# A change to a kernel

A Trainium2 kernel in Tile. Each change is traced through the code before it is run; then its result is given, and at the end why.

## The inputs

From the reference program:

~~~python
kernel_name = 'mk_gnn_resnorm_d4_gnn_r8_89de73'
~~~

The reference program's inputs, by name, type and shape:

~~~text
x: float32 [12500, 64]
src: int32 [200000]
dst: int32 [200000]
edge_type_33: int32 [200000]
edge_weight1: float32 [200000, 1]
L0_gnn_relation_emb: float32 [32, 64]
L1_gnn_msg_W: float32 [2, 64, 129]
L1_gnn_msg_b: float32 [2, 64]
L1_gnn_gru_Wih: float32 [2, 192, 64]
L1_gnn_gru_bih: float32 [2, 192]
L1_gnn_gru_Whh: float32 [2, 192, 64]
L1_gnn_gru_bhh: float32 [2, 192]
L2_gnn_W1_l: float32 [64, 16]
L2_gnn_b1: float32 [16]
L2_gnn_W1_r: float32 [64, 16]
L2_gnn_W2_l: float32 [16, 64]
L2_gnn_b2: float32 [64]
L2_gnn_W2_r: float32 [16, 64]
L3_gnn_W1_l: float32 [128, 64]
L3_gnn_b1: float32 [128]
L3_gnn_W1_r: float32 [128, 64]
L3_gnn_W2_l: float32 [64, 128]
L3_gnn_b2: float32 [64]
L3_gnn_W2_r: float32 [64, 128]
~~~

## The kernel

This version passes the check below. Parts that the changes do not touch are left out, as marked.

~~~python
from contextlib import ExitStack
import numpy as np
import concourse.bass as bass
import concourse.tile as tile
from concourse import mybir
from concourse.bass import ds
from concourse.masks import make_identity
from concourse._compat import with_exitstack
F32 = mybir.dt.float32
BF16 = mybir.dt.bfloat16
I32 = mybir.dt.int32
I16 = mybir.dt.int16
# ... lines 13 to 19 left out
P = 128
N = 12500
E = 200000
D = 64
NB = (N + P - 1) // P
# ... lines 25 to 28 left out
G = 7
# ... lines 30 to 43 left out
GN = 2 * P
NG = NB // 2
# ... lines 46 to 51 left out
HG = 7
# ... lines 53 to 62 left out
def general(ctx: ExitStack, tc: tile.TileContext, ins, out: bass.AP):
    nc = tc.nc
    vec, act, pool, pe = nc.vector, nc.scalar, nc.gpsimd, nc.tensor
    tt, ts, stt, copy = vec.tensor_tensor, vec.tensor_scalar, vec.scalar_tensor_tensor, vec.tensor_copy
    const = ctx.enter_context(tc.tile_pool(name="const", bufs=1))
    dram = ctx.enter_context(tc.tile_pool(name="dram", bufs=1, space=DRAM))
# ... lines 69 to 94 left out
    nc.sync.dma_start(out=t2_b, in_=ins["t2_b"].to_broadcast([P, D]))
# ... lines 96 to 99 left out
    with ExitStack() as st:
# ... lines 101 to 105 left out
        before = sp.tile([P, P], F32, name="before")
# ... lines 107 to 125 left out
        for key, other, meta, w, blk in (("src", "dst", meta_s, 4, blk_s), ("dst", "src", meta_d, 2, blk_d)):
# ... lines 127 to 160 left out
            tt(ge, tile_no.unsqueeze(2).to_broadcast([VP, VJ, NB]),
               end[:VP].unsqueeze(1).to_broadcast([VP, VJ, NB]), OP.is_ge)
# ... lines 163 to 167 left out
            slot = sp.tile([EP, EJ], F32, name="slot")
# ... lines 169 to 182 left out
            with tc.For_i(0, EJ, SCAT) as j:
# ... lines 184 to 188 left out
                for c in range(SCAT):
# ... lines 190 to 194 left out
                    done.append(s)
    keep = ctx.enter_context(tc.tile_pool(name="keep", bufs=1))
# ... lines 197 to 222 left out
    def gather(o, table, ix):
        pool.indirect_dma_start(out=o, out_offset=None, in_=table[:, :],
                                in_offset=bass.IndirectOffsetOnAxis(ap=ix, axis=0))
    def one_hot(o, col, width):
        n = col.shape[1]
        tt(o, iota_n[:, :width].unsqueeze(1).to_broadcast([P, n, width]),
           col.unsqueeze(2).to_broadcast([P, n, width]), OP.is_equal)
# ... lines 230 to 237 left out
    def add_to_blocks(ps, bt, v0, w):
        vals = blocks_of(bt, v0, DVE)
        for k in range(G):
            s = acc[:, ds(vals[k] * w, w)]
            i = tt(s, s, ps[:, k * w : (k + 1) * w], OP.add)
        used[DVE].append(i)
    def sum_rows(table, w, meta, mw, blk):
        vec.memset(acc[:, : NB * w], 0.0)
        with ExitStack() as st:
            wp = st.enter_context(tc.tile_pool(name="sum_w", bufs=4))
            pp = st.enter_context(tc.tile_pool(name="sum_p", bufs=4, space=PSUM))
            with tc.For_i(0, NT, TI) as i:
                used.clear()
                mt, bt, ix = load_tiles(wp, meta, mw, blk, i)
                for v0 in range(0, TI, G):
                    gt = wp.tile([P, G, w], F32, name="gt")
                    for k in range(G):
                        gather(gt[:, k, :], table, ix[:, v0 + k : v0 + k + 1])
                    oh = wp.tile([P, G, P], F32, name="oh")
                    one_hot(oh, mt[:, v0 : v0 + G, 1], P)
                    ps = pp.tile([P, G * w], F32, name="ps")
                    for k in range(G):
                        pe.matmul(ps[:, k * w : (k + 1) * w], oh[:, k, :], gt[:, k, :], start=True, stop=True)
                    add_to_blocks(ps, bt, v0, w)
    def layer_norm(cp, o, y):
# ... lines 263 to 266 left out
        tt(y, y, s.unsqueeze(2).to_broadcast([P, n, D]), OP.subtract)
# ... lines 268 to 273 left out
        tt(o, y, v.unsqueeze(2).to_broadcast([P, n, D]), OP.mult)
# ... lines 275 to 310 left out
    def edge_coefficients(cp, T, HS, RS, dots):
# ... lines 312 to 314 left out
        def both(a):
            return a.unsqueeze(1).to_broadcast([P, 2, SB])
# ... lines 317 to 464 left out
    def hyper_hop(table):
        w = D + 2
        vec.memset(acc, 0.0)
        with ExitStack() as st:
            wp = st.enter_context(tc.tile_pool(name="hop_w", bufs=2))
            cp = st.enter_context(tc.tile_pool(name="hop_c", bufs=1))
            pp = st.enter_context(tc.tile_pool(name="hop_p", bufs=1, space=PSUM))
            with tc.For_i(0, NT, TI) as i:
                used.clear()
                mt, bt, ix = load_tiles(wp, meta_s, 4, blk_s, i)
                for s0 in range(0, TI, SB):
                    T = wp.tile([P, SB, D + 2], F32, name="T")
                    HS = wp.tile([P, SB, HW], F32, name="HS")
                    RS = wp.tile([P, SB, D + 2], F32, name="RS")
# ... lines 479 to 481 left out
                    for g0 in range(0, SB, G):
                        v0, gs = s0 + g0, slice(g0, g0 + G)
                        for k in range(G):
                            gather(T[:, g0 + k, :], table, ix[:, v0 + k : v0 + k + 1])
# ... lines 486 to 505 left out
                        used[PE].append(m)
# ... lines 507 to 513 left out
                    for g0 in range(0, SB, G):
                        v0, gs = s0 + g0, slice(g0, g0 + G)
                        def wide(c):
                            return c[:, gs].unsqueeze(2).to_broadcast([P, G, D])
# ... lines 518 to 529 left out
                        ps = pp.tile([P, G * w], F32, name="ps", bufs=2)
                        for k in range(G):
                            pe.matmul(ps[:, k * w : (k + 1) * w], oh[:, g0 + k, :], msg[:, k, :],
                                      start=True, stop=True)
                        add_to_blocks(ps, bt, v0, w)
    for hop in range(2):
        hyper_hop(hyper_nodes())
        av = acc_of(D + 2)
        with tc.tile_pool(name="c1", bufs=2) as cp:
# ... lines 539 to 541 left out
            for c, cs in chunks():
                e = H[:, cs, 0:D]
                tt(e, av[:, cs, 0:D], d[:, cs].unsqueeze(2).to_broadcast([P, CH, D]), OP.mult)
# ... lines 545 to 551 left out
                tt(e, e, s.unsqueeze(2).to_broadcast([P, CH, D]), OP.mult)
# ... lines 553 to 563 left out
    for r in range(2):
# ... lines 565 to 569 left out
        with ExitStack() as st:
            wp = st.enter_context(tc.tile_pool(name="gru_w", bufs=2))
            pp = st.enter_context(tc.tile_pool(name="gru_p", bufs=1, space=PSUM))
            for b0, n in groups():
# ... lines 574 to 576 left out
                tt(u[:, :n, D:], cur[:, bs, 0:D], cur[:, bs, D + 1 : D + 2].to_broadcast([P, n, D]), OP.mult)
# ... lines 578 to 589 left out
                at = wp.tile([D + 1, GB, P], F32, name="at")
# ... lines 591 to 613 left out
    with ExitStack() as l2:
# ... lines 615 to 618 left out
        with ExitStack() as st:
            wp = st.enter_context(tc.tile_pool(name="s1_w", bufs=2))
            pp = st.enter_context(tc.tile_pool(name="s1_p", bufs=2, space=PSUM))
# ... lines 622 to 627 left out
                py = pp.tile([P, GB, 32], F32, name="py")
# ... lines 629 to 639 left out
        tt(h16, av[:, :, 0:16], dinv.unsqueeze(2).to_broadcast([P, NB, 16]), OP.mult)
# ... lines 641 to 646 left out
        tt(hc[:, :, 0:16], acc_of(16), dinv.unsqueeze(2).to_broadcast([P, NB, 16]), OP.mult)
        with ExitStack() as st:
            wp = st.enter_context(tc.tile_pool(name="s2_w", bufs=2))
            pp = st.enter_context(tc.tile_pool(name="s2_p", bufs=2, space=PSUM))
# ... lines 651 to 656 left out
                py = pp.tile([P, GB, D], F32, name="py")
# ... lines 658 to 667 left out
    with ExitStack() as st:
        wp = st.enter_context(tc.tile_pool(name="t_w", bufs=2))
        pp = st.enter_context(tc.tile_pool(name="t_p", bufs=2, space=PSUM))
        for b0, n in groups():
            bs = slice(b0, b0 + n)
            m = wp.tile([P, GB, D], F32, name="m")
            tt(m[:, :n, :], av[:, bs, :], dinv[:, bs].unsqueeze(2).to_broadcast([P, n, D]), OP.mult)
# ... lines 675 to 694 left out
            tt(H[:, bs, 0:D], pq[:, :n, D:], t2_b.unsqueeze(1).to_broadcast([P, n, D]), OP.add)
    sum_rows(table, D, meta_d, 2, blk_d)
    with tc.tile_pool(name="c3", bufs=2) as cp:
        for c, cs in chunks():
            t = cp.tile([P, CH, D], F32, name="t")
            tt(t, av[:, cs, :], dinv[:, cs].unsqueeze(2).to_broadcast([P, CH, D]), OP.mult)
# ... lines 701 to 717 left out
def fast(ctx: ExitStack, tc: tile.TileContext, ins, out: bass.AP, flag):
    nc = tc.nc
    vec, act, pool, pe = nc.vector, nc.scalar, nc.gpsimd, nc.tensor
    tt, ts, stt, copy = vec.tensor_tensor, vec.tensor_scalar, vec.scalar_tensor_tensor, vec.tensor_copy
    const = ctx.enter_context(tc.tile_pool(name="const", bufs=1))
    dram = ctx.enter_context(tc.tile_pool(name="dram", bufs=1, space=DRAM))
# ... lines 724 to 734 left out
    slc = const.tile([P, NG, NG], F16, name="slc")
# ... lines 736 to 738 left out
    d_rows = dram.tile([NG, NG, P], F16, name="d_rows")
    s_rows = dram.tile([NG, NG, P], F16, name="s_rows")
    l_code = dram.tile([EP * EJ], F32, name="l_code")
    l_pay = dram.tile([NPAY, EP * EJ], BF16, name="l_pay")
    with ExitStack() as st:
        sp = st.enter_context(tc.tile_pool(name="sort", bufs=1))
        begin = sp.tile([1, NG], I32, name="begin")
        with ExitStack() as pre:
            sw = pre.enter_context(tc.tile_pool(name="list", bufs=1))
# ... lines 748 to 762 left out
            at = sw.tile([1, NG], F32, name="at")
# ... lines 764 to 772 left out
            for f, k in ((0, "src"), (1, "dst")):
                lo = sw.tile([EP, EJ], I32, name=f"lo{f}")
                ts(lo, keys[k], GN - 1, None, OP.bitwise_and)
# ... lines 776 to 784 left out
        pp = st.enter_context(tc.tile_pool(name="bk_p", bufs=1, space=PSUM))
# ... lines 786 to 804 left out
        dlc = fixed("dlc", [P, NG, NG], F16)
# ... lines 806 to 808 left out
        for b in range(NG):
# ... lines 810 to 817 left out
            tt(og, iota_a, ga.unsqueeze(1).to_broadcast([P, GA, WC]), OP.is_equal)
# ... lines 819 to 836 left out
            while n > 1:
# ... lines 838 to 846 left out
            act.copy(rk, rank.unsqueeze(2).to_broadcast([P, WC, P]))
            lane = wp.tile([P, WC, P], BF16, name="lane")
            tt(lane, iota_l.unsqueeze(1).to_broadcast([P, WC, P]), rk, OP.is_equal)
            v = wp.tile([P, NPAY, NG, WC], BF16, name="v")
            vr = v.rearrange("p f a c -> p (f a) c")
            for f in range(NPAY):
                tt(v[:, f], og[:, 0:NG, :], pay[:, f, :].unsqueeze(1).to_broadcast([P, NG, WC]), OP.mult)
            po = pp.tile([P, 3, P], F32, name="po", bufs=2)
            for c in range(WC):
                for i, r in enumerate((0, 2 * NG, NPAY * NG - P)):
# ... lines 857 to 871 left out
            act.activation(slc[:, :, b], tr[:, 0, :], AF.Copy, bias=-1.0)
            act.activation(dlc[:, b, :], tr[:, 1, :], AF.Copy, bias=-1.0)
            act.copy(ws[:, :, k], tr[:, 2, :])
            if k == IG - 1:
                bs = slice(b + 1 - IG, b + 1)
                nc.sync.dma_start(out=wgt[:, :, bs], in_=ws)
                for i, r in enumerate((hr[:NG], hr[NG:], yr)):
                    nc.sync.dma_start(out=hop_rows[:, b // IG, i, :, :], in_=r)
                nc.sync.dma_start(out=d_rows[:, bs, :], in_=hr[NG:])
                nc.sync.dma_start(out=s_rows[bs, :, :].rearrange("b a p -> a b p"), in_=hr[:NG])
        nc.sync.dma_start(out=d_cols, in_=dlc)
# ... lines 883 to 913 left out
    def layer_norm(cp, o, y):
# ... lines 915 to 918 left out
        tt(y, y, s.unsqueeze(2).to_broadcast([P, n, D]), OP.subtract)
# ... lines 920 to 925 left out
        tt(o, y, v.unsqueeze(2).to_broadcast([P, n, D]), OP.mult)
# ... lines 927 to 931 left out
    hk = hops.enter_context(tc.tile_pool(name="hop_k", bufs=1))
    HE = slice(3, 3 + D)
    iota_r = hk.tile([P, GN, HG], F16, name="iota_r")
    pool.iota(iota_r, pattern=[[1, GN], [0, HG]], base=0, channel_multiplier=0, allow_small_or_imprecise_dtypes=True)
# ... lines 936 to 958 left out
        for at, by in ((NREL, NREL), (2 * NREL, NREL), (3 * NREL, 1000)):
# ... lines 960 to 962 left out
    def hyper_nodes(res):
        table = dram.tile([NP, TW], F32, name="tab_h", bufs=2)
        heads = dram.tile([NP, 3 * RW], BF16, name="heads", bufs=2)
        with tc.tile_pool(name="hn", bufs=2) as cp:
            H = cp.tile([P, NB, HN], F32, name="H", bufs=1)
            for c, cs in chunks():
                t = cp.tile([P, CH, D], F32, name="t")
                if res is None:
# ... lines 971 to 1004 left out
    def mean_direction(cp, o, t, cs):
        tt(o, t, dinv[:, cs].unsqueeze(2).to_broadcast([P, CH, D]), OP.mult)
# ... lines 1007 to 1013 left out
        tt(o, o, s.unsqueeze(2).to_broadcast([P, CH, D]), OP.mult)
    def in_order(todo):
        def part(a):
            return a.tensor.name, a.offset, a.offset + sum((n - 1) * s for s, n in a.ap[1:])
        def meet(xs, ys):
            return any(p[0] == q[0] and p[1] <= q[2] and q[1] <= p[2] for p in map(part, xs) for q in map(part, ys))
# ... lines 1020 to 1026 left out
        at, res = {}, []
        while len(res) < n:
# ... lines 1029 to 1032 left out
            res.append(todo[j][0:2])
        return res
    def edge_coefficients(cp, nn, hc, hd, t_tr):
# ... lines 1036 to 1038 left out
        def both(a):
            return a.unsqueeze(1).to_broadcast([P, 2, HT])
        def wait():
            todo.append([])
        def later(do, on_act=False):
            def record(out, *args, **kw):
                ins = [a for a in args if isinstance(a, bass.AP)]
                todo[-1].append((lambda: do(out, *args, **kw), on_act, [out], ins))
            return record
        tt, ts, stt = later(vec.tensor_tensor), later(vec.tensor_scalar), later(vec.scalar_tensor_tensor)
# ... lines 1049 to 1180 left out
    by_edge = dram.tile([NG * NS, P, GN, HG], BF16, name="by_edge")
    def hyper_hop(heads, extra, res, first):
        w = 3 * D + extra
        n_all = NG * NS
        with ExitStack() as st:
            wp = st.enter_context(tc.tile_pool(name="hop_w", bufs=2))
            cp = st.enter_context(tc.tile_pool(name="hop_c", bufs=1))
            pp = st.enter_context(tc.tile_pool(name="hop_p", bufs=2, space=PSUM))
            st.enter_context(tc.manual_schedule(engines={PE, DVE, mybir.EngineType.Activation, mybir.EngineType.Pool}))
            head, T, HS, RS, cols, coef, wx, mx, ps, gen, pm, oh = ({} for _ in range(12))
            def front(n):
                k, g = divmod(n, NS)
                if g == 0:
                    head[k] = wp.tile([P, 2, 3 * RW], BF16, name="hx")
                    nc.sync.dma_start(out=head[k], in_=rows(heads)[:, 2 * k : 2 * k + 2, :])
                    if extra:
                        wk = wp.tile([P, NG], F32, name="wk")
                        nc.sync.dma_start(out=wk, in_=wgt[:, k, :])
                        wx[k] = wp.tile([P, NG, 4], BF16, name="wx", bufs=4)
                        pool.tensor_copy(wx[k][:, :, 0], wk)
                        pool.tensor_tensor(wk, wk, wx[k][:, :, 0], OP.subtract)
                        pool.tensor_copy(wx[k][:, :, 1], wk)
                        pool.tensor_tensor(wx[k][:, :, 2], wk, wx[k][:, :, 1], OP.subtract)
                        pool.memset(wx[k][:, :, 3], 1.0)
                o = wp.tile([P, 5, HG, P], BF16, name="o", bufs=2 if first else 3)
                if first:
                    row = wp.tile([P, 3, HG, P], F16, name="row")
                    nc.sync.dma_start(out=row, in_=hop_rows[k : k + 1, g].rearrange(
                        "a f b p -> a (f b p)").to_broadcast([P, 3 * HG * P]))
                    ts(o[:, 0:2], row[:, 0:2], iota_p[:, 0:1], None, OP.is_equal)
                    ts(o[:, 2:4], row[:, 0:2], iota_p[:, 1:2], None, OP.is_equal)
                    ts(o[:, 4], row[:, 2], iota_f, None, OP.is_equal)
# ... lines 1213 to 1239 left out
            def dots(n):
                k, g = divmod(n, NS)
# ... lines 1242 to 1254 left out
                for i, o in enumerate((hd[:, 0, s], hd[:, 1, s], t_tr[:, s])):
                    vec.tensor_reduce(o, q[:, i], AX.X, OP.add)
                    yield
            def weigh_tails(n):
                k, g = divmod(n, NS)
                c = coef[k][1][:, g * HG : (g + 1) * HG].unsqueeze(2).to_broadcast([P, HG, D])
                tt(T[n][:, :, 3:], T[n][:, :, 3:], c, OP.mult)
                yield
            def weigh(n, rels):
                k, g = divmod(n, NS)
# ... lines 1265 to 1267 left out
            def add(n):
                pm[n] = pp.tile([P, HG, D], F32, name="pm")
                for i, x in enumerate((HS[n][:, :, 0:D], RS[n][:, :, 3:], T[n][:, :, 3:])):
# ... lines 1271 to 1279 left out
            def onehots(n):
                k, g = divmod(n, NS)
                s = slice(g * HG, (g + 1) * HG)
                if extra:
                    pool.tensor_copy(mx[n][:, :, 3 * D :], wx[k][:, s, :])
                oh[n] = wp.tile([P, GN, HG], BF16, name="oh", bufs=2 if first else 3)
                if first:
                    tt(oh[n], iota_r, slc[:, k, s].unsqueeze(1).to_broadcast([P, GN, HG]), OP.is_equal)
# ... lines 1288 to 1291 left out
            def scatter(n):
                k, g = divmod(n, NS)
                if g == 0:
                    ps[k] = pp.tile([P, 2, w], F32, name="ps", bufs=1)
                for t in range(HG):
                    for q in range(2):
                        pe.matmul(ps[k][:, q, :], oh[n][:, q * P : (q + 1) * P, t], mx[n][:, t, :],
                                  start=g + t + q == 0, stop=g * HG + t == HT - 1, skip_group_check=True)
                del mx[n], pm[n], oh[n]
            def finish(k):
                parts = wp.tile([P, 2, w], F32, name="parts", bufs=1)
                act.copy(parts, ps[k])
# ... lines 1304 to 1310 left out
                if extra:
# ... lines 1312 to 1318 left out
            def phases(k, waits, limit):
                todo, c = gen[k]
                n = 0
                while todo and n < limit:
                    if not todo[0]:
                        todo.pop(0)
# ... lines 1325 to 1331 left out
                    do, on_act = todo[0].pop(0)
                    if on_act:
                        behind.append(do)
# ... lines 1335 to 1344 left out
            for s in range(n_all + lag_m + 3):
# ... lines 1346 to 1348 left out
                def more():
                    if fr is not None:
                        next(fr, None)
# ... lines 1352 to 1355 left out
                if has(lag_w):
                    bulk.append(weigh_tails(s - lag_w))
                if has(lag_m):
                    bulk.append(onehots(s - lag_m))
                if has(lag_d):
                    bulk.append(dots(s - lag_d))
                if has(lag_m + 2) and (s - lag_m - 2) % NS == NS - 1:
                    bulk.append(finish((s - lag_m - 2) // NS))
                bulk = chain(*bulk)
                k, g = divmod(s - lag_d - NS, NS)
                if 0 <= k < NG and g < len(PLAN):
                    if g == 0:
                        gen[k] = edge_coefficients(cp, *cols[k])
                    for _ in phases(k, *PLAN[g]):
                        next(bulk, None)
                for _ in bulk:
                    pass
                more()
                if has(lag_m):
                    less(s - lag_m, 0)
                if has(lag_w):
                    weigh(s - lag_w, 0)
                if has(lag_m):
                    part(s - lag_m, 1)
                more()
                if has(lag_m):
                    less(s - lag_m, 1)
                if has(lag_w):
                    weigh(s - lag_w, 1)
                if has(lag_m):
                    part(s - lag_m, 2)
                for do in behind:
                    do()
                more()
                if has(lag_m + 1):
                    scatter(s - lag_m - 1)
                if has(lag_w):
                    add(s - lag_w)
            assert not (gen or pm or mx or HS)
    res = None
    for hop in range(2):
        table, heads = hyper_nodes(res)
        res = dram.tile([NP, D], F32, name="res", bufs=2)
        hyper_hop(heads, 0 if hop else 4, res, hop == 0)
        if hop == 0:
            ts(dinv, wc[:, :, 1], 1.0, None, OP.max)
            vec.reciprocal(dinv, dinv)
    hops.close()
    keep = ctx.enter_context(tc.tile_pool(name="keep", bufs=1))
    def weights(name, shape):
        t = keep.tile(shape, F32, name=f"w_{name}")
        nc.sync.dma_start(out=t, in_=ins[name])
        return t
    msg_e = keep.tile([P, 2, D], F32, name="msg_e")
    nc.sync.dma_start(out=msg_e, in_=ins["msg_e"].rearrange("t k f -> k t f"))
    msg_n = keep.tile([XW, 2, D], F32, name="msg_n")
    nc.sync.dma_start(out=msg_n, in_=ins["msg_n"].rearrange("t k f -> k t f"))
    gru_i = keep.tile([D + 1, 2, 3 * D], F32, name="gru_i")
    nc.sync.dma_start(out=gru_i, in_=ins["gru_i"].rearrange("t k f -> k t f"))
    gru_h = keep.tile([XW, 2, 3 * D], F32, name="gru_h")
    nc.sync.dma_start(out=gru_h, in_=ins["gru_h"].rearrange("t k f -> k t f"))
    s1_w = weights("s1", [XW, 32])
    s2_w = weights("s2", [33, D])
    t1_l = weights("t1_l", [D, P])
    t1_r = weights("t1_r", [XW, P])
    t2_w = weights("t2", [P, 2 * D])
    t2_b = keep.tile([P, D], F32, name="t2_b")
    nc.sync.dma_start(out=t2_b, in_=ins["t2_b"].to_broadcast([P, D]))
    X = keep.tile([P, NB, XW], F32, name="X")
    H = keep.tile([P, NB, XW], F32, name="H")
    hc, xr = H[:, :, 0:33], H[:, :, 33:49]
    tabs = [keep.tile([P, NB, 3 * D], BF16, name=f"xs{i}") for i in range(2)]
    at_t = [keep.tile([D + 1, 2, P], F32, name=f"at{i}") for i in range(2)]
    for t in at_t:
        vec.memset(t[D : D + 1], 1.0)
    PG = 2 * HG
    iota_r = keep.tile([P, GN, PG], F16, name="iota_r")
    pool.iota(iota_r, pattern=[[1, GN], [0, PG]], base=0, channel_multiplier=0, allow_small_or_imprecise_dtypes=True)
    dlc = keep.tile([P, NG, NG], F16, name="dlc")
    nc.sync.dma_start(out=dlc, in_=d_cols)
    with tc.tile_pool(name="c1", bufs=2) as cp:
        for c, cs in chunks():
            t = cp.tile([P, CH, D], F32, name="t")
            load_x(t, c)
            e1 = cp.tile([P, CH, D], F32, name="e1")
            nc.sync.dma_start(out=e1, in_=rows(table)[:, cs, 3:])
            r = cp.tile([P, CH, D], F32, name="r")
            nc.sync.dma_start(out=r, in_=rows(res)[:, cs, :])
            e = cp.tile([P, CH, D], F32, name="e")
            mean_direction(cp, e, r, cs)
            stt(e, e1, 0.5, e, OP.mult, OP.add)
            stt(e, t, 0.25, e, OP.mult, OP.add)
            tt(t, t, e, OP.add)
            layer_norm(cp, X[:, cs, 0:D], t)
            split(cp, tabs[0][:, cs, :], X[:, cs, 0:D], D)
    copy(X[:, :, D : D + 2], wc)
    vec.memset(X[:, :, D + 2 : XW], 1.0)
    copy(H[:, :, D:XW], X[:, :, D:XW])
# ... lines 1454 to 1526 stand in the diff
            scatter(*pend.pop(0))
    def total(o, ps, w):
        vec.tensor_reduce(o, ps[:, :, 0 : 3 * w].rearrange("p h (i d) -> p h d i", i=3), AX.X, OP.add)
        yield
    def norm(o, y):
        s = wp.tile([P, 2], F32, name="n_s")
        vec.tensor_reduce(s, y, AX.X, OP.add)
        yield
        ts(s, s, 1.0 / D, None, OP.mult)
        yield
        tt(y, y, s.unsqueeze(2).to_broadcast([P, 2, D]), OP.subtract)
        yield
        q = wp.tile([P, 2, D], F32, name="n_q")
        act.activation(q, y, AF.Square)
        yield
        v = wp.tile([P, 2], F32, name="n_v")
        vec.tensor_reduce(v, q, AX.X, OP.add)
        yield
        act.activation(v, v, AF.Sqrt, bias=eps, scale=1.0 / D)
        yield
        vec.reciprocal(v, v)
        yield
        tt(o, y, v.unsqueeze(2).to_broadcast([P, 2, D]), OP.mult)
        yield
    def parts_of(o, x, w):
        act.copy(o[:, :, 0:w], x)
        yield
        r = wp.tile([P, 2, D], F32, name="sp_r")[:, :, :w]
        tt(r, x, o[:, :, 0:w], OP.subtract)
        yield
        act.copy(o[:, :, w : 2 * w], r)
        yield
        tt(o[:, :, 2 * w : 3 * w], r, o[:, :, w : 2 * w], OP.subtract)
        yield
    def pair(k):
        return slice(2 * k, 2 * k + 2)
    def mean(o, t, k):
        tt(o, t, dinv[:, pair(k)].unsqueeze(2).to_broadcast([P, 2, t.shape[2]]), OP.mult)
    def gru_node(r):
        cur = X if r == 0 else H
        def node(k, ps):
            bs = pair(k)
            u = wp.tile([P, 2, 2 * D], F32, name="u")
            yield from total(u[:, :, 0:D], ps, D)
            tt(u[:, :, D:], cur[:, bs, 0:D], cur[:, bs, D + 1 : D + 2].to_broadcast([P, 2, D]), OP.mult)
            yield
            pu = bank("n0", 1, [P, 4, P])
            for b in range(2):
                pe.transpose(pu[:, b, :], u[:, b, :], ident)
                pe.transpose(pu[:XW, 2 + b, :], cur[:, 2 * k + b, 0:XW], ident)
            yield
            ut = wp.tile([P, 2, P], F32, name="fa")
            act.copy(ut, pu[:, 0:2, :])
            vt = wp.tile([P, 2, P], F32, name="fb")[:XW]
            act.copy(vt, pu[:XW, 2:4, :])
            yield
            pa = bank("n1", 1, [D, 2, P])
            pe.matmul(pa, msg_e[:, r, :], ut, start=True, stop=False)
            pe.matmul(pa, msg_n[:, r, :], vt, start=False, stop=True)
            yield
            at = at_t[k % 2]
            act.copy(at[:D], pa)
            yield
            pg = bank("n2", 1, [P, 2, 4 * D])
            for b in range(2):
                pe.matmul(pg[:, b, 0 : 2 * D], at[:, b, :], gru_i[:, r, 0 : 2 * D], start=True, stop=False)
                pe.matmul(pg[:, b, 0 : 2 * D], vt[:, b, :], gru_h[:, r, 0 : 2 * D], start=False, stop=True)
                pe.matmul(pg[:, b, 2 * D : 3 * D], at[:, b, :], gru_i[:, r, 2 * D :], start=True, stop=True)
                pe.matmul(pg[:, b, 3 * D :], vt[:, b, :], gru_h[:, r, 2 * D :], start=True, stop=True)
                yield
            rz = wp.tile([P, 2, 2 * D], F32, name="rz")
            act.activation(rz, pg[:, :, 0 : 2 * D], AF.Sigmoid)
            yield
            c = wp.tile([P, 2, D], F32, name="c")
            tt(c, rz[:, :, 0:D], pg[:, :, 3 * D :], OP.mult)
            yield
            tt(c, c, pg[:, :, 2 * D : 3 * D], OP.add)
            yield
            act.activation(c, c, AF.Tanh)
            yield
# ... lines 1607 to 1611 left out
            if r == 0:
                tt(H[:, bs, 0:D], y, c, OP.add)
                yield
                yield from parts_of(tabs[1][:, bs, :], H[:, bs, 0:D], D)
# ... lines 1616 to 1621 left out
            pv = bank("n0", 1, [P, 2, P])
# ... lines 1623 to 1628 left out
            py = bank("n1", 1, [P, 2, 32])
# ... lines 1630 to 1636 left out
            vec.memset(tabs[0][:, bs, 48:49], 1.0)
            yield from parts_of(tabs[0][:, bs, :], hc[:, bs, 0:16], 16)
        return node
    def first_mean(k, ps):
        bs = pair(k)
        d = dinv[:, bs]
        ts(d, ps[:, :, 48], 1.0, None, OP.max)
        yield
        vec.reciprocal(d, d)
        t = wp.tile([P, 2, 16], F32, name="m16")
        yield from total(t, ps, 16)
        mean(t, t, k)
        yield
        tt(t, t, xr[:, bs, :], OP.add)
        yield
        h16 = hc[:, bs, 16:32]
        vec.tensor_relu(h16, t)
        yield
        yield from parts_of(tabs[1][:, bs, :], h16, 16)
    def second_mean(k, ps):
        bs = pair(k)
        t = wp.tile([P, 2, 16], F32, name="m16")
        yield from total(t, ps, 16)
        mean(hc[:, bs, 0:16], t, k)
        yield
        pv = bank("n0", 1, [P, 2, P])
        for b in range(2):
            pe.transpose(pv[:33, b, :], hc[:, 2 * k + b, :], ident)
        yield
        vt = wp.tile([P, 2, P], F32, name="fb")[:33]
        act.copy(vt, pv[:33])
        yield
        py = bank("n1", 1, [P, 2, D])
        for b in range(2):
            pe.matmul(py[:, b, :], vt[:, b, :], s2_w, start=True, stop=True)
        yield
        y = wp.tile([P, 2, D], F32, name="y")
        tt(y, X[:, bs, 0:D], py, OP.add)
        yield
        yield from norm(X[:, bs, 0:D], y)
        yield from parts_of(tabs[0][:, bs, :], X[:, bs, 0:D], D)
    def third_mean(k, ps):
        bs = pair(k)
        t = wp.tile([P, 2, D], F32, name="y")
        yield from total(t, ps, D)
        mean(t, t, k)
        yield
        pu = bank("n0", 1, [P, 4, P])
        for b in range(2):
            pe.transpose(pu[:D, b, :], t[:, b, :], ident)
            pe.transpose(pu[:XW, 2 + b, :], X[:, 2 * k + b, :], ident)
        yield
        mt = wp.tile([P, 2, P], F32, name="fa")[:D]
        act.copy(mt, pu[:D, 0:2, :])
        vt = wp.tile([P, 2, P], F32, name="fb")[:XW]
        act.copy(vt, pu[:XW, 2:4, :])
        yield
        ph = bank("n1", 1, [P, 2, P])
        pe.matmul(ph, t1_l, mt, start=True, stop=False)
        pe.matmul(ph, t1_r, vt, start=False, stop=True)
        yield
        ht = wp.tile([P, 2, P], F32, name="fc")
        act.activation(ht, ph, AF.Relu)
        yield
        pq = bank("n2", 1, [P, 2, P])
        for b in range(2):
            pe.matmul(pq[:, b, :], ht[:, b, :], t2_w, start=True, stop=True)
        yield
        q = wp.tile([P, 2, D], F32, name="q")
        act.copy(q, pq[:, :, 0:D])
        tt(H[:, bs, 0:D], pq[:, :, D:], t2_b.unsqueeze(1).to_broadcast([P, 2, D]), OP.add)
        yield
        yield from parts_of(tabs[1][:, bs, :], q, D)
    def last_mean(k, ps):
        bs = pair(k)
        t = wp.tile([P, 2, D], F32, name="y")
        yield from total(t, ps, D)
        mean(t, t, k)
        yield
        tt(t, t, H[:, bs, 0:D], OP.add)
        yield
        tt(t, t, X[:, bs, 0:D], OP.add)
        yield
        o = wp.tile([P, 2, D], F32, name="o_out")
        yield from norm(o, t)
        if k < NG - 1:
            nc.sync.dma_start(out=o_rows[:, bs, :], in_=o)
# ... lines 1724 to 1736 stand in the diff
    rel = f["L0_gnn_relation_emb"]
    msg_w, msg_b = f["L1_gnn_msg_W"], f["L1_gnn_msg_b"]
    rnds = msg_w.shape[0]
    swap = lambda a: np.swapaxes(a, 1, 2)
    return {
        "x": f["x"],
        "src": f["src"].reshape(EP, EJ),
        "dst": f["dst"].reshape(EP, EJ),
        "etype": f["edge_type_33"].reshape(EP, EJ),
        "eweight": f["edge_weight1"].reshape(EP, EJ),
        "rel": np.concatenate([rel[-1:], rel]),
        "msg_e": swap(msg_w[:, :, : 2 * D]),
        "msg_n": np.concatenate([zeros(rnds, D, D), swap(msg_w[:, :, 2 * D :]), msg_b[:, None, :], zeros(rnds, 1, D)], 1),
        "gru_i": np.concatenate([swap(f["L1_gnn_gru_Wih"]), f["L1_gnn_gru_bih"][:, None, :]], 1),
        "gru_h": np.concatenate([swap(f["L1_gnn_gru_Whh"]), zeros(rnds, 2, 3 * D), f["L1_gnn_gru_bhh"][:, None, :]], 1),
        "s1": np.concatenate([
            np.concatenate([f["L2_gnn_W1_l"], f["L2_gnn_W1_r"]], 1), zeros(2, 32),
            np.concatenate([zeros(1, 16), f["L2_gnn_b1"][None]], 1)]),
        "s2": np.concatenate([f["L2_gnn_W2_l"], f["L2_gnn_W2_r"], f["L2_gnn_b2"][None]]),
        "t1_l": f["L3_gnn_W1_l"].T,
        "t1_r": np.concatenate([f["L3_gnn_W1_r"].T, zeros(2, P), f["L3_gnn_b1"][None]]),
        "t2": np.concatenate([f["L3_gnn_W2_l"].T, f["L3_gnn_W2_r"].T], 1),
        "t2_b": f["L3_gnn_b2"][None],
    }
def kernel(**inputs):
    import concourse.bacc as _bacc
    from concourse.bass_utils import run_bass_kernel_spmd as _run
    nc = _bacc.Bacc("TRN2", target_bir_lowering=False, num_devices=1)
    arrays, ins = {}, {}
    for name, a in _layout(inputs).items():
        a = np.ascontiguousarray(a)
        arrays[f"in_{name}_dram"] = a
        ins[name] = nc.dram_tensor(f"in_{name}_dram", a.shape, mybir.dt.from_np(a.dtype), kind="ExternalInput").ap()
    out = nc.dram_tensor("out_0_dram", (N, D), F32, kind="ExternalOutput").ap()
    with tile.TileContext(nc) as tc:
        tile_gnn_stack(tc, ins, out)
    r = _run(nc, [arrays], core_ids=[0])
    return r.results[0]["out_0_dram"]
~~~

## The check

Each version is built for the chip and then run in the instruction-level simulator with its race detector on. The run must end, and the outputs must be finite and agree with the reference within bounds. A version can fail by a data race, a semaphore race, a deadlock, NaN or inf, wrong values, a read of memory that it has not written, or a refusal by the build. The simulator fills memory that was never written with NaN and refuses most reads of bytes that still belong to an earlier tile. Tile gives a tile its slot at its first write; tiles of one tag take their slots in the order in which the code first writes them, while other ready work may be reordered; a deadlock over slots is found when the kernel is built.

## Change 1, to the kernel above

~~~diff
--- before.py
+++ after.py
@@ -1454,73 +1454,75 @@
     wp = ctx.enter_context(tc.tile_pool(name="pass_w", bufs=2))
     pp = ctx.enter_context(tc.tile_pool(name="pass_p", bufs=1, space=PSUM))
     ctx.enter_context(tc.manual_schedule(engines={PE, DVE, mybir.EngineType.Activation, mybir.EngineType.Pool}))
+    APART = 2
     queue = []
     def bank(name, bufs, shape):
         n = int(np.prod(shape[1:]))
         t = pp.tile([P, 512], F32, name=name, bufs=bufs)[: shape[0], :n]
         return t if len(shape) == 2 else t.rearrange("p (a b) -> p a b", a=shape[1])
-    def advance(n):
-        while queue and n > 0:
-            if next(queue[0][2], queue) is queue:
-                queue.pop(0)
-            else:
-                n -= 1
-    def sum_pass(no, xs, g_rows, s_cols, w, node, rate, extra=0):
+    clock = [0]
+    def piece(e):
+        if next(e[3], queue) is queue:
+            queue.remove(e)
+    def tick():
+        clock[0] += 1
+        for e in list(queue):
+            if (clock[0] - e[2]) % APART == 0:
+                piece(e)
+    def sum_pass(no, xs, g_rows, s_cols, w, node, extra=0):
         wx = 3 * w + extra
         nj = min(HG, 512 // wx)
-        steps = [(k, j0, min(PG, NG - j0)) for k in range(NG) for j0 in range(0, NG, PG)]
-        pend, ps = [], {}
-        def prepare(k, j0, n):
+        all_tiles = NG * NG
+        rows_flat = g_rows.rearrange("k j p -> (k j p)")
+        cols_flat = s_cols.rearrange("p k j -> p (k j)")
+        steps = [(t, min(PG, all_tiles - t)) for t in range(0, all_tiles, PG)]
+        pend, ps, ready = [], {}, []
+        def prepare(t0, n):
             row = wp.tile([P, PG, P], F16, name="row")
-            nc.sync.dma_start(out=row[:, :n, :], in_=g_rows[k : k + 1, j0 : j0 + n, :].rearrange(
-                "o g p -> o (g p)").to_broadcast([P, n * P]))
+            nc.sync.dma_start(out=row[:, :n, :], in_=rows_flat[t0 * P : (t0 + n) * P].unsqueeze(0).to_broadcast([P, n * P]))
             o = wp.tile([P, 2, PG, P], BF16, name="o")
             s = wp.tile([P, GN, PG], BF16, name="s")
             ready.append((o, s))
             for q in range(2):
                 ts(o[:, q, :n, :], row[:, :n, :], iota_p[:, q : q + 1], None, OP.is_equal)
                 yield
-            tt(s[:, :, :n], iota_r[:, :, :n], s_cols[:, k, j0 : j0 + n].unsqueeze(1).to_broadcast([P, GN, n]),
+            tt(s[:, :, :n], iota_r[:, :, :n], cols_flat[:, t0 : t0 + n].unsqueeze(1).to_broadcast([P, GN, n]),
                OP.is_equal)
             yield
-        def gather(k, js, o):
+        def gather(js, o, prep):
             pg = bank("pg", 3, [P, nj, wx])
-            for t, (j, jo) in enumerate(js):
+            for t, (k, j, jo) in enumerate(js):
+                while queue and queue[0][0] < no and queue[0][1] <= j:
+                    for e in list(queue):
+                        piece(e)
                 for q in range(2):
                     pe.matmul(pg[:, t, :], o[:, q, jo, :], xs[:, 2 * j + q, 0:wx], start=q == 0, stop=q == 1)
+                if t % 2 or len(js) == 1:
+                    next(prep, None)
+                    tick()
             gb = wp.tile([P, 6 * D], BF16, name="gb", bufs=4)[:, : nj * wx].rearrange("p (a b) -> p a b", a=nj)
             act.copy(gb[:, : len(js), :], pg[:, : len(js), :])
             return gb
-        def scatter(k, js, s, gb):
-            if js[0][0] == 0:
-                ps[k] = bank("ps", 2, [P, 2, wx])
-            for t, (j, jo) in enumerate(js):
+        def scatter(js, s, gb):
+            for t, (k, j, jo) in enumerate(js):
+                if j == 0:
+                    ps[k] = bank("ps", 2, [P, 2, wx])
                 for h in range(2):
                     pe.matmul(ps[k][:, h, :], s[:, h * P : (h + 1) * P, jo], gb[:, t, :],
                               start=j + h == 0, stop=j == NG - 1, skip_group_check=True)
-                if (t + 1) * rate // len(js) > t * rate // len(js):
-                    advance((t + 1) * rate // len(js) - t * rate // len(js))
-            if js[-1][0] == NG - 1:
-                queue.append((no, k, node(k, ps.pop(k))))
-        ready = []
+                if j == NG - 1:
+                    queue.append((no, k, clock[0], node(k, ps.pop(k))))
         for _ in prepare(*steps[0]):
             pass
-        for i, (k, j0, n) in enumerate(steps):
+        for i, (t0, n) in enumerate(steps):
             o, s = ready.pop(0)
             prep = prepare(*steps[i + 1]) if i + 1 < len(steps) else iter(())
-            units = [range(t, min(t + nj, n)) for t in range(0, n, nj)]
-            for u in units:
-                js = [(j0 + t, t) for t in u]
-                while queue and queue[0][0] < no and queue[0][1] <= js[-1][0]:
-                    advance(1)
-                gb = gather(k, js, o)
-                pend.append((k, js, s, gb))
-                for _ in range(-(-3 // len(units))):
-                    next(prep, None)
-                if len(pend) > 2:
+            for u in range(0, n, nj):
+                js = [(*divmod(t0 + t, NG), t) for t in range(u, min(u + nj, n))]
+                gb = gather(js, o, prep)
+                pend.append((js, s, gb))
+                if len(pend) > (2 if nj == 2 else 1):
                     scatter(*pend.pop(0))
-                if len(queue) > 1:
-                    advance(rate)
             for _ in prep:
                 pass
         while pend:
@@ -1724,13 +1726,15 @@
         else:
             nc.sync.dma_start(out=o_rows[:, 2 * k, :], in_=o[:, 0, :])
             nc.sync.dma_start(out=out[(NB - 1) * P :, :], in_=o[:LAST, 1, :])
-    sum_pass(0, tabs[0], d_rows, slc, D, gru_node(0), 1)
-    sum_pass(1, tabs[1], d_rows, slc, D, gru_node(1), 2)
-    sum_pass(2, tabs[0], s_rows, dlc, 16, first_mean, 2, extra=1)
-    sum_pass(3, tabs[1], s_rows, dlc, 16, second_mean, 4)
-    sum_pass(4, tabs[0], s_rows, dlc, D, third_mean, 1)
-    sum_pass(5, tabs[1], s_rows, dlc, D, last_mean, 1)
-    advance(1 << 20)
+    sum_pass(0, tabs[0], d_rows, slc, D, gru_node(0))
+    sum_pass(1, tabs[1], d_rows, slc, D, gru_node(1))
+    sum_pass(2, tabs[0], s_rows, dlc, 16, first_mean, extra=1)
+    sum_pass(3, tabs[1], s_rows, dlc, 16, second_mean)
+    sum_pass(4, tabs[0], s_rows, dlc, D, third_mean)
+    sum_pass(5, tabs[1], s_rows, dlc, D, last_mean)
+    while queue:
+        for e in list(queue):
+            piece(e)
 def _layout(i):
     f = {k: np.asarray(v) for k, v in i.items()}
     zeros = lambda *s: np.zeros(s, np.float32)
~~~

### Trace

1. Hunks in order.
 - `APART = 2`, `clock`, `piece` and `tick` replace `advance`. Every queued node now gets one piece on every second tick, so several nodes interleave over tags `n0`, `n1`, `n2` (1 buf each) and the `pass_w` tags (2 bufs).
 - `steps` runs over 2401 flat tiles in chunks of `PG` = 14, so one step may span two k. `rows_flat` and `cols_flat` index `row` and `s`.
 - `gather` now calls `next(prep, None)` and `tick()` between its matmuls, and holds the drain of the earlier pass.
 - `scatter` takes k per tile. The pend threshold becomes `2 if nj == 2 else 1`.
 - The calls lose `rate`, and the final drain advances all entries.

2. Flat indices. `g_rows` is [49, 49, 128] and contiguous, so (k j p) flattens with element offset `t0 * P`. `s_cols` is [P, 49, 49] and contiguous, so (k j) flattens as well. There are 171 full steps (2394 tiles) and a last one of n = 7, t0 = 2394, ending at 2401. `divmod(t0 + t, NG)` gives (0,0) at tile 0, (0,48) at 48, (1,0) at 49 and (48,48) at 2400. The row slice unsqueezes to [1, n*128] and broadcasts to [P, n*128], the old shape. This closes.

3. PSUM space. `pg` 3 + `ps` 2 + `n0`, `n1`, `n2` = 8 banks of 2 KiB, unchanged. A unit that spans k holds ps[k] and ps[k+1]: two bufs. ps[k] is read by the first pieces of node k, within a few ticks of `queue.append`, while ps[k+2] starts about 49 tiles later. `start=j + h == 0` clears the bits of its own bank once. This closes.

4. Queue handling. `queue.remove(e)` compares tuples that differ in (no, k), and the loops walk `list(queue)`. Is the head always the oldest? Entries are appended in (no, k) order, and before the j = 48 matmul of a new pass's k = 0 every earlier node is drained. No node of the new pass exists by then, since its k = 0 needs j = 48. So the tabs are written before their reads in program order, and passes do not mix in the queue.

5. Interleaved nodes, nj = 2 (w = 64, wx = 192, 512 // 192 = 2). There is one tick per two tiles, about 24.5 per k, so nodes lie about 12 pieces apart. In gru_node, `n0` lives over pieces 3 to 4, `n1` over 5 to 6, and `n2` over 7 to 11; one neighbour 12 pieces behind misses all three. For r = 1 the second use of `n0` and `n1` follows left-out lines, so its distance from node k+2 cannot be fixed here and is not judged.

6. Slots of `s`, nj = 2. `s` has 2 bufs, so s(i+1) needs the slot of s(i-1). Each unit makes one `next(prep)`: o q0 in unit 0, o q1 in unit 1, the `tt(s...)` in unit 2. At the start of step i, pend holds two units of step i-1. They are scattered at the ends of units 0 and 1. The `tt` in unit 2 therefore comes after the last read of s(i-1). This closes by one unit.

7. Slots of `s`, nj = 7 (pass 2: wx = 3*16 + 1 = 49, 512 // 49 = 10, min with 7). `if t % 2 or len(js) == 1` fires at t = 1, 3 and 5 of a unit. In unit 0 of step i this gives ts q0, ts q1, and at t = 5 `tt(s[:, :, :n], ...)` for s(i+1). With threshold 1, pend still holds (i-1, unit 1) until this gather returns. So the DVE `tt` takes the slot of s(i-1) ahead, in program order, of the PE scatter that last reads it.

8. Is that a cycle in itself? DVE waits for PE, and PE must only finish t = 6 of the gather and then run that scatter. For an ordinary step the t = 6 matmuls need o(i), xs and a pg slot, all supplied earlier. A PE piece emitted by the tick at t = 5 reads results of pieces from earlier ticks, ahead of the `tt`. The gb of the pending unit was copied before. With nothing from DVE needed in between, PE reaches the scatter and the slot is freed. An ordinary step closes.

9. What if the drain falls between t = 5 and that scatter? The drain is `while queue and queue[0][0] < no and queue[0][1] <= j`, run before each tile's matmuls. In pass 2, step 3 has t0 = 42; unit 0 is tiles 42 to 48, so t = 6 is exactly k = 0, j = 48. The order there is:
 - t = 5, j = 47: drain until node 47 of pass 1 ends, matmuls, then the third `next(prep)` emits the DVE `tt` for s(4).
 - t = 6, j = 48: drain until node 48 of pass 1 ends, then the matmuls.
 - `act.copy(gb...)`, `pend.append`, `scatter` of (step 2, unit 1), tiles 35 to 41.

10. Is node 48 still unfinished at t = 6? It was appended when pass 1 flushed pend. Tiles 0 to 47 of pass 2 give 3 ticks per 7 tiles, about 21 ticks, so about 10 pieces from ticks. The printed pieces of gru_node(1) alone number 12 up to `AF.Tanh` plus 4 in `parts_of`, so 10 do not finish it. The drain for node 47 advances it too, but it stops when node 47 ends, and node 48 runs about 11 pieces behind, the lag of one k in pass 1. One tick at t = 5 adds at most one piece. So node 48 has pieces left, at least the `parts_of` ones writing `tabs[0][:, 96:98, ...]` with `tt(r, x, ...)` and the last `tt(o[:, :, 2 * w : 3 * w], ...)`, both on DVE.

11. The waits.
 - DVE `tt` s(4): s(2) and s(3) hold the two slots, s(2) until scatter (2, unit 1) has run on PE.
 - DVE pieces of node 48: behind that `tt`, since `manual_schedule` lists DVE and PE and keeps each in code order. The Trainium skill's PSUM page calls the VectorE queue strict FIFO and has MATMULs start and complete in program order.
 - PE matmul for j = 48 reads `xs[:, 96, 0:49]` and `xs[:, 97, 0:49]`, including the third part written by those DVE pieces.
 - PE scatter (2, unit 1): behind that matmul.
 This is a closed ring, DVE slot wait → PE scatter → PE gather → DVE parts → DVE slot wait. It needs no left-out line.

12. Did the earlier code have it? There the drain for `js[-1][0]` came before the gather and all `next(prep)` calls after it. The third call sat immediately before the scatter that freed the slot, with no tab-dependent PE work in between. The new placement inside the gather creates the ring.

13. Pass 3 has the same geometry, but first_mean has only about 9 pieces and node 48 gets about 10 from ticks, so it may be done in time. Passes 4 and 5 have nj = 2 and follow step 6. Slots of `gb`: 4 bufs against at most 3 live units. Slots of `o`: all reads of o(i-1) are gathers, already issued.

14. Weighing. Flat indexing, PSUM, queue and tab order hold. The ring in pass 2 at tile 48 is fixed by code order and slot counts on every schedule, and slots are settled at build time, before any value is computed. The forecast is a deadlock over tag `s`, reported by the build.

Verdict before the run: it deadlocks (chance of passing: 6 in 100).

### Result

The version deadlocked.

~~~text
DeadlockException: Deadlock detected!
Tile row_168944 (needed by I-168945, InstDMACopy from kernel.py::1482) is waiting for a slot of tag 'row' (without tag= or offset=, a tile's tag is its name) of pool 'pass_w' (bufs=2); all of that tag's slots are held by row_168797, row_168872.
Tile s_168672 (needed by I-168723, InstTensorTensor from kernel.py::1489) is waiting for a slot of tag 's' (without tag= or offset=, a tile's tag is its name) of pool 'pass_w' (bufs=2); all of that tag's slots are held by s_168495, s_168584.
If the tiles on a line above must be live at the same time, raise bufs= for their tag or give some of them another tag.
  line 1775, in kernel: with tile.TileContext(nc) as tc:
~~~

## Trying a fix

Steps 7 to 11 found this. The second line of the message is s(4), s_168672, refused in the `tt` while s(2) and s(3), s_168495 and s_168584, hold both slots; the `row` line is its backlog. The third `next(prep, None)` must follow the freeing scatter.

~~~diff
--- before.py
+++ after.py
@@ -1499,5 +1499,6 @@
                     pe.matmul(pg[:, t, :], o[:, q, jo, :], xs[:, 2 * j + q, 0:wx], start=q == 0, stop=q == 1)
                 if t % 2 or len(js) == 1:
-                    next(prep, None)
+                    if t < 4:
+                        next(prep, None)
                     tick()
             gb = wp.tile([P, 6 * D], BF16, name="gb", bufs=4)[:, : nj * wx].rearrange("p (a b) -> p a b", a=nj)
~~~

With nj = 7, unit 0 now emits only the two `ts` calls; the `tt` on `s` comes at t = 1 of unit 1, after the scatter of the previous step's last unit. Node 48's drain then precedes that `tt`. With nj = 2 nothing moves, and no buffer grows. The remaining risk is a second fault in passes 2 to 5, which the deadlock hid; the printed tags of those nodes fit their slots, so a pass is likely. Chance of passing: 82 in 100.

The patched version passed the check.

The run confirms that moving the third `prepare` piece out of unit 0 breaks the ring, and no second fault appeared; the patched version was not run on a chip. The patch cures the fault. At `nj` = 7, `s` is written in unit 1 instead of unit 0. "must follow the freeing scatter" is too strong: a third slot for `s` would also break this ring, if space allows.

## Why change 1 failed

The rule comes from the code: tag `s` has two slots, `manual_schedule` keeps each engine in code order, and a slot is freed only after its last reader. A write that waits for a slot may therefore stand before the freeing `scatter` only if what PE runs up to that `scatter` needs nothing queued behind that write. The earlier code kept this: at `nj` = 7 the write stood right before that `scatter` in steps of two units. In a step of n = 7, which has one unit, it stood one gather earlier, but that gather belonged to the next k and read tabs that were already written.

On a chip. The build stops while the instructions are being ordered, so no program exists and nothing reaches a chip.

The trace in hindsight. The forecast before the first run was right. Steps 7 to 11 decided it: the third `next(prep)` at t = 5, the drain at t = 6, and the freeing scatter behind both. Step 12 is false where it puts the third call of the earlier code always right before the freeing scatter: in a step of n = 7 at `nj` = 7, `pend` still held a unit of the step before, which was scattered only after the next step's first gather. No ring came of it, since the drain up to j = 48 of k = 0 stood before that call and later k had nothing to drain.

Recounted: 171 × 14 = 2394; seven units give 21 ticks, about 10 pieces; gru_node prints 12 pieces up to `AF.Tanh` and 4 in `parts_of`; first_mean has 9.

Step 10 holds whatever the length of the node's left-out tail. Node 47 is queued 23 ticks before node 48, so a drain to the end of node 47 leaves node 48 about 11 pieces short; without that drain the ticks give node 48 at most 11 of its 16 or more pieces. The message agrees on tag `s` but does not name node 48. The pass of the patched version settles the doubt left open in step 5 about `n0` and `n1`, as far as the build and simulator go, since the patch changes nothing at `nj` = 2. It does not settle the one in step 13, since the patch moves the `s` write in pass 3 too, but the printed code does: 20 ticks of pass 3 come before the third `next(prep)` of step 3, and the 9 pieces of `first_mean` need 18, so node 48 is done in time and closes no ring there. The trace named no second fault, and the run showed none.

To carry over. When slot-taking writes are moved between matmuls under a fixed engine order, find for each unit size the scatter that frees the slot, and check that no PE instruction ahead of it waits on work queued behind the new write; include pass boundaries, where a drain adds such work.
